# A change to a kernel

A Trainium2 kernel in raw Bass. Each change is traced through the code before it is run; then its result is given, and at the end why.

## The inputs

From the reference program:

~~~python
kernel_name = 'mk_flamingo_gated_d1_seqx_r2_ac3e38'
~~~

The reference program's inputs, by name, type and shape:

~~~text
x: float32 [2, 2048, 512]
ctx_768: float32 [2, 77, 384]
mask_BxS2_bf1: bool [2, 77]
g_xattn: float32 [1]
g_ffn: float32 [1]
L0_xattn_Wq: float32 [512, 512]
L0_xattn_Wk: float32 [384, 512]
L0_xattn_Wv: float32 [384, 512]
L0_xattn_Wo: float32 [512, 512]
L0_ffn_clip_x: float32 [1]
L0_ffn_clip_down: float32 [1]
L0_ffn_w_gate: float32 [1408, 512]
L0_ffn_w_up: float32 [1408, 512]
L0_ffn_w_down: float32 [512, 1408]
~~~

## The kernel

This version passes the check below. Parts that the changes do not touch are left out, as marked.

~~~python
from contextlib import ExitStack
import concourse.bass as bass
from concourse import mybir
F32 = mybir.dt.float32
F32R = mybir.dt.float32r
BF16 = mybir.dt.bfloat16
I8 = mybir.dt.int8
I32 = mybir.dt.int32
U8 = mybir.dt.uint8
ACT = mybir.ActivationFunctionType
ALU = mybir.AluOpType
X = mybir.AxisListType.X
RMAX = bass.bass_isa.ReduceOp.max
P = 128
B = 2
S = 2048
D = 512
KD = D // P
C = 384
KC = C // P
M = 77
H = 16
HD = D // H
HG = P // HD
NT = B * S // P
# ... lines 26 to 28 left out
HW = HH * M
GW = HG * M
KB = -(-HW // P)
VW = HD + 1
# ... lines 33 to 35 left out
NG = B * S // G
NS = 4
EPS = 1e-5
QMAX = 127.0
SCALE = HD ** -0.5
def heads_of(k):
    return P * k // M, (min(P * k + P, HW) - 1) // M
SLOT0 = [sum(heads_of(j)[1] - heads_of(j)[0] + 1 for j in range(k)) for k in range(KB + 1)]
ROWS = [min(P, HW - P * k) for k in range(KB)]
CHUNKS = [(0, 4), (4, 8), (8, 2 * KB)]
def flamingo_block(nc, x, ctx_in, mask, g_xattn, g_ffn, Wq, Wk, Wv, Wo, clip_x, clip_down,
                   w_gate, w_up, w_down, out):
    x_v = x.rearrange("b (t p) d -> p (b t) d", p=P)
# ... lines 49 to 51 left out
    with top:
        def tensors(stack):
            def sb(name, shape, dt=F32):
                return stack.enter_context(nc.sbuf_tensor("sb_" + name, shape, dt))
            def pb(name, shape, dt=F32):
                return stack.enter_context(nc.psum_tensor("ps_" + name, shape, dt))
            def sem(name):
                return stack.enter_context(nc.semaphore(name))
            return sb, pb, sem
        sb, _, sem = tensors(top)
        x1 = sb("x1", [P, NT, D])
        wgu = sb("wgu", [P, 2, KD, I], BF16)
        identf = sb("identf", [P, P])
        identb = sb("identb", [P, P], BF16)
        rs2 = sb("rs2", [P, NT])
        nb2 = sb("nb2", [P, NT])
        xmax = sb("xmax", [P, NT])
        swgu = sb("swgu", [P, 2 * KI])
        swd = sb("swd", [P, KD])
        mhalf = sb("mhalf", [P, 1])
# ... lines 72 to 78 stand in the diff
        with attn:
            sb, _, sem = tensors(attn)
            wq_hi = sb("wq_hi", [P, KD, D], F32R)
            wq_lo = sb("wq_lo", [P, KD, D], F32R)
            xT_hi = [sb(f"xT_hi{i}", [P, KD, 2 * P], F32R) for i in range(2)]
            xT_lo = [sb(f"xT_lo{i}", [P, KD, 2 * P], F32R) for i in range(2)]
# ... lines 85 to 88 left out
            k_hi = sb("k_hi", [P, B, KD, GW], F32R)
            k_lo = sb("k_lo", [P, B, KD, GW], F32R)
            vblk = sb("vblk", [P, B, 2, SLOT0[KB], VW])
            work = ExitStack()
            with work:
                sb, pb, sem = tensors(work)
                sg_e = sb("sg_e", [P, 2])
# ... lines 96 to 118 left out
                w_am = sb("w_am", [P, 1])
# ... lines 120 to 123 left out
                p_p = [pb(f"p{i}", [P, 4, P]) for i in range(2)]
                p_ob = pb("o", [P, 512])
                p_o = p_ob[:, 0:HH * VW].rearrange("p (h d) -> p h d", h=HH)
                p_y = pb("y", [P, D])
                LATE = NT - 2 * (KC + KD)
                wk_raw = x1[:, LATE:LATE + KC, :]
                wv_raw = x1[:, LATE + KC:LATE + 2 * KC, :]
                wq_raw = x1[:, LATE + 2 * KC:LATE + 2 * KC + KD, :]
                wo_raw = x1[:, LATE + 2 * KC + KD:NT, :]
                c_sb = prob[0][0:M, :, :].rearrange("p a n -> p (a n)")[:, 0:B * C]\
                    .rearrange("p (b c) -> p b c", b=B)
                cTs = prob[1][:, :, :].rearrange("p a n -> p (a n)")
# ... lines 136 to 160 stand in the diff
                l_wq = sem("l_wq")
                l_wo = sem("l_wo")
                l_v = sem("l_v")
                l_x = [sem(f"l_x{i}") for i in range(6)]
# ... lines 165 to 175 stand in the diff
                v_klo = sem("v_klo")
                v_wq = sem("v_wq")
                v_wo = sem("v_wo")
                a_tg = sem("a_tg")
                a_khi = sem("a_khi")
                a_wq = sem("a_wq")
# ... lines 182 to 192 left out
                v_zero = sem("v_zero")
# ... lines 194 to 240 left out
                def row(n):
                    return x1[:, span(n), :].rearrange("p a d -> p (a d)")
# ... lines 243 to 251 left out
                @block.sync
                def _(sp):
                    def weights(k):
                        return k.rearrange("(k p) n -> p k n", p=P)
                    def rows(w):
                        if w:
# ... lines 258 to 273 stand in the diff
                            r0, r1 = max(P * k, M * h), min(P * k + P, M * h + M, HW)
                            sp.dma_start(vblk[r0 - P * k:r1 - P * k, :, :, SLOT0[k] + h - head0, :],
                                         v_sb[r0 - M * h:r1 - M * h, :, h:H:HH, :]).then_inc(l_v, 16)
                    rows(1)
                    sp.dma_start(wo_raw, weights(Wo)).then_inc(l_wo, 16)
                    sp.dma_start(x1[:, 8:12, :], x_v[:, 8:12, :]).then_inc(l_x[3], 16)
                    for w in range(2, NW):
                        rows(w)
                @block.gpsimd
                def _(pool):
                    def deviation(n, t):
                        mv, rs, nb = mv1[t % 2], rs1[t % 2], nb1[t % 2]
                        wait(pool, v_st, n + 1)
                        wait(pool, g_nb, n)
                        wait(pool, a_xn, n - 1)
                        pool.tensor_tensor(ve[:, :], mv[:, 1:2], eps[:, :], ALU.add).then_inc(g_self, 1)
                        pool.tensor_tensor(nmean[:, :], mv[:, 0:1], minus[:, :], ALU.mult).then_inc(g_self, 1)
                        wait(pool, g_self, 3 * n + 2)
                        pool.tensor_tensor(rs[:, :], ve[:, :], mhalf[:, :], ALU.pow).then_inc(g_self, 1)
                        wait(pool, g_self, 3 * n + 3)
                        pool.tensor_tensor(nb[:, :], nmean[:, :], rs[:, :], ALU.mult).then_inc(g_nb, 1)
                    def deviation2(m):
                        wait(pool, v_st2, m + 1)
                        wait(pool, g_nb2, m)
                        pool.tensor_tensor(ve2[:, :], mvt[:, 1:2], eps[:, :], ALU.add).then_inc(g_self2, 1)
                        pool.tensor_tensor(nmean2[:, :], mvt[:, 0:1], minus[:, :], ALU.mult).then_inc(g_self2, 1)
# ... lines 300 to 302 left out
                        pool.tensor_tensor(nb2[:, span(m)], nmean2[:, :], rs2[:, span(m)], ALU.mult)\
                            .then_inc(g_nb2, 1)
                    def slot(n, t):
                        if runs(n + 5, NT):
                            deviation(n + 5, t + 5)
                        if runs(n - 3, NT):
                            deviation2(n - 3)
                        if runs(n, NW):
                            wait(pool, v_wam, n + 1)
                            wait(pool, v_wi8, n + 1)
                            wait(pool, t_wT, n)
                            pool.tensor_tensor(swgu[:, span(n)], w_am[:, :], step[:, :], ALU.mult).then_inc(g_sc, 1)
                            pool.tensor_copy(w_bf[:, :], w_i8[:, :]).then_inc(g_wbf, 1)
                    pool.memset(identf[:, :], 0.0).then_inc(g_zero, 1)
# ... lines 317 to 332 stand in the diff
                def _(act):
                    def normalise(n, t):
                        wait(act, g_nb, n + 1)
                        wait(act, t_x, n)
                        act.activation(xn[:, :], x1[:, span(n), :].rearrange("p a d -> p (a d)"), ACT.Identity,
                                       bias=nb1[t % 2][:, :], scale=rs1[t % 2][:, :]).then_inc(a_xn, 1)
                    def x_part(n, t):
                        wait(act, t_x, n + 1)
                        wait(act, t_q, n - t % 2 - 2)
                        act.copy(xT_hi[t // 2][:, :, t % 2 * P:(t % 2 + 1) * P], p_x[:, :, :]).then_inc(a_xhi, 1)
                    def q_part(m, t):
                        wait(act, t_q, m + 1)
                        wait(act, t_s, 2 * (m - t % 2) - 4)
                        act.copy(q_hi[t // 2][:, t % 2 * 2:t % 2 * 2 + 2, :], p_q[:, :, :]).then_inc(a_qhi, 1)
                    def slot(n, t):
                        if runs(n - 2, NT):
# ... lines 349 to 351 left out
                            act.copy(oT(n - 2)[0], p_x[:, :, :]).then_inc(a_ohi, 1)
                        if isinstance(n, int) and n == 1:
                            act.wait_ge(l_v, 16 * SLOT0[KB])
                        for c, (k0, k1) in enumerate(CHUNKS):
                            if c == 2 and runs(n - 4, NT):
                                wait(act, g_nb2, n - 3)
                                wait(act, v_xmax, n - 3)
                                act.activation(xabs[:, :], row(n - 4), ACT.Abs, bias=nb2[:, span(n - 4)],
                                               scale=rs2[:, span(n - 4)]).then_inc(a_abs, 1)
                            if runs(n - 1, NT):
                                wait(act, t_p, 3 * (n - 1) + c + 1)
                                wait(act, t_o, 2 * (n - 1) - (c == 0))
                                act.copy(pT[:, k0:k1, :], p_p[c % 2][:, 0:k1 - k0, :]).then_inc(a_p, 1)
                        if runs(n - 1, NW):
                            wait(act, t_wT, n)
                            w = n - 1
                            act.copy(wgu[:, span(w // KI), :, span(w % KI * P, P)]
                                     .rearrange("p a k i -> p (a k) i"),
                                     p_x[:, :, 0:P // 2].bitcast(BF16)).then_inc(a_wT, 1)
                        for half in range(2):
                            if runs(n, NT):
                                wait(act, v_sub, 2 * n + half + 1)
                                act.activation(prob[t % 2][:, half, :], prob[t % 2][:, half, :], ACT.Exp,
                                               scale=SCALE).then_inc(a_exp, 1)
                            if half == 0 and runs(n + 2, NT):
                                q_part(n + 2, (t + 2) % 4)
                        if runs(n + 4, NT):
                            x_part(n + 4, t)
                        if runs(n + 5, NT):
                            normalise(n + 5, t + 5)
                        if isinstance(n, int) and n == 1:
# ... lines 383 to 423 stand in the diff
                @block.vector
                def _(dve):
                    def stats(n):
                        dve.bn_stats(bn1[:, :], x1[:, span(n), :].rearrange("p a d -> p (a d)")).then_inc(v_bn, 1)
                    def stats_end(n, t):
                        dve.bn_aggr(mv1[t % 2][:, :], bn1[:, :]).then_inc(v_st, 1)
                    def stats_both(n):
                        wait(dve, v_st, n)
                        stats(n)
                        wait(dve, v_bn, n + 1)
                        wait(dve, g_nb, n - 1)
                        stats_end(n, n)
                    def x_part(n, t):
                        wait(dve, a_xhi, n + 1)
                        wait(dve, t_q, n - t % 2 - 2)
                        cols = slice(t % 2 * P, (t % 2 + 1) * P)
                        dve.tensor_tensor(xT_lo[t // 2][:, :, cols], p_x[:, :, :],
                                          xT_hi[t // 2][:, :, cols].bitcast(F32), ALU.subtract).then_inc(v_xlo, 1)
                    def q_part(m, t):
                        wait(dve, a_qhi, m + 1)
                        wait(dve, t_s, 2 * (m - t % 2) - 4)
                        chunks = slice(t % 2 * 2, t % 2 * 2 + 2)
                        dve.tensor_tensor(q_lo[t // 2][:, chunks, :], p_q[:, :, :],
                                          q_hi[t // 2][:, chunks, :].bitcast(F32), ALU.subtract).then_inc(v_qlo, 1)
                    def half_scores():
                        return p_s[:, :, 0:GW].rearrange("p g (h m) -> p g h m", h=HG)
                    def scores_max(n, half):
                        wait(dve, t_s, 2 * n + half + 1)
                        wait(dve, v_sub, 2 * n + half)
                        dve.tensor_reduce(smax[:, half, :].rearrange("p (g h) -> p g h", g=2), half_scores(), X,
                                          ALU.max).then_inc(v_max, 1)
                    def scores_sub(n, t, half):
                        wait(dve, v_max, 2 * n + half + 1)
                        wait(dve, t_p, 3 * (n - 1))
                        dve.tensor_tensor(
                            prob[t % 2][:, half, :].rearrange("p (g h m) -> p g h m", g=2, h=HG), half_scores(),
                            smax[:, half, :].rearrange("p (g h) -> p g h", g=2).unsqueeze(3)
                            .broadcast_to([P, 2, HG, M]), ALU.subtract).then_inc(v_sub, 1)
                    def outputs_rec(n, half):
                        wait(dve, t_o, 2 * n + half + 1)
                        wait(dve, v_o, 2 * n + half)
                        dve.reciprocal(rden[:, half, :], p_o[:, :, HD]).then_inc(v_rec, 1)
                    def outputs_norm(n, half):
                        wait(dve, v_rec, 2 * n + half + 1)
                        wait(dve, t_oT, n)
                        dve.tensor_tensor(o_sb[:, half * HH * HD:(half + 1) * HH * HD]
                                          .rearrange("p (h d) -> p h d", h=HH), p_o[:, :, 0:HD],
                                          rden[:, half, :].unsqueeze(2).broadcast_to([P, HH, HD]), ALU.mult)\
                           .then_inc(v_o, 1)
                    def out_part(m):
# ... lines 474 to 477 left out
                        dve.tensor_tensor(o_lo, p_x[:, :, :], o_hi.bitcast(F32), ALU.subtract).then_inc(v_olo, 1)
                    def slot(n, t):
# ... lines 480 to 484 left out
                        if runs(m, NT):
                            wait(dve, t_y, m + 1)
                            dve.tensor_tensor(row(m), y_bank(m), row(m), ALU.add).then_inc(v_x1, 1)
# ... lines 488 to 491 left out
                        if isinstance(n, int) and n == 0:
                            stats_both(5)
                            dve.tensor_scalar(sg_1[:, :], sg_e[:, :], 1.0, None, ALU.add).then_inc(v_sig, 1)
# ... lines 495 to 512 left out
                        if runs(n, NW):
                            wait(dve, v_wam, n + 1)
                            wait(dve, v_wi8, n)
                            dve.reciprocal(w_inv[:, :], w_am[:, :]).then_inc(v_winv, 1)
# ... lines 517 to 520 left out
                        if runs(n, NW):
                            wait(dve, v_winv, n + 1)
                            wait(dve, g_wbf, n)
                            dve.tensor_scalar(w_i8[:, :], w_in[:, :], w_inv[:, :], QMAX, ALU.mult, ALU.mult)\
# ... lines 525 to 527 left out
                        if isinstance(n, int) and n == 2:
                            dve.wait_ge(a_wo, 1)
                            dve.tensor_tensor(wo_lo[:, :, :], wo_raw, wo_hi[:, :, :].bitcast(F32),
                                              ALU.subtract).then_inc(v_wo, 1)
                        if runs(n - 4, NT):
                            wait(dve, a_abs, n - 3)
                            dve.tensor_reduce(xmax[:, span(n - 4)], xabs[:, :], X, ALU.max).then_inc(v_xmax, 1)
                        if runs(n + 2, NT):
                            q_part(n + 2, (t + 2) % 4)
                        if runs(n + 6, NT):
                            wait(dve, v_st, n + 6)
                            if isinstance(n, int) and n + 6 == 8:
                                dve.wait_ge(l_x[3], 16)
                            if isinstance(n, int) and n + 6 == 9:
                                dve.wait_ge(l_x[4], 16)
                            if isinstance(n, int) and n + 6 == NT - KD:
                                dve.wait_ge(l_x[5], 16)
# ... lines 545 to 548 left out
                        if runs(n - 1, NT):
                            outputs_norm(n - 1, 1)
                        if runs(n + 6, NT):
                            wait(dve, v_bn, n + 7)
                            wait(dve, g_nb, n + 5)
                        if runs(n + 4, NT):
# ... lines 555 to 634 stand in the diff
                    def three(o, hi, lo, rhi, rlo, first, last):
                        pe.matmul(o, hi, rhi, start=first, stop=False)
                        pe.matmul(o, hi, rlo, start=False, stop=False)
                        return pe.matmul(o, lo, rhi, start=False, stop=last)
                    def x_transpose(n):
                        wait(pe, a_xn, n + 1)
                        wait(pe, v_xlo, n)
                        for k in range(KD):
                            last = pe.transpose(p_x[:, k, :], xn[:, k * P:(k + 1) * P], identf[:, :])
                        last.then_inc(t_x, 1)
                    def queries(m, t, part):
                        if part == 0:
                            wait(pe, v_xlo, m - t % 2 + 2)
                            wait(pe, v_qlo, m)
                        g = t % 2 * 2 + part
                        cols = slice(g * P, (g + 1) * P)
                        xh, xl = xT_hi[t // 2], xT_lo[t // 2]
                        for k in range(KD):
                            last = three(p_q[:, part, :], wq_hi[:, k, cols], wq_lo[:, k, cols],
                                         xh[:, k, :], xl[:, k, :], k == 0, k == KD - 1)
                        if part:
                            last.then_inc(t_q, 1)
                    def scores(n, t, half):
# ... lines 658 to 660 left out
                        rows = slice(t % 2 * P, (t % 2 + 1) * P)
                        for i in range(2):
                            g = 2 * half + i
                            qh, ql = q_hi[t // 2][:, g, rows], q_lo[t // 2][:, g, rows]
# ... lines 665 to 667 left out
                            pe.matmul(s, qh, keys(k_hi), start=True, stop=False)
                            pe.matmul(s, qh, keys(k_lo), start=False, stop=False)
                            last = pe.matmul(s, ql, keys(k_hi), start=False, stop=True)
                        last.then_inc(t_s, 1)
                    def prob_transpose(n, t, c):
                        wait(pe, a_exp, 2 * n + (1 if c == 0 else 2))
                        wait(pe, a_p, 3 * n + (0, -1, 1)[c])
                        if isinstance(n, int) and n == 0:
                            pe.wait_ge(v_zero, 1)
                        k0, k1 = CHUNKS[c]
                        for k in range(k0, k1):
                            half, j = divmod(k, KB)
                            last = pe.transpose(p_p[c % 2][0:ROWS[j], k - k0, :],
                                                prob[t % 2][:, half, P * j:P * j + ROWS[j]], identf[:, :])
                        last.then_inc(t_p, 1)
                    def outputs(n, half):
# ... lines 684 to 686 left out
                        for j in range(KB):
                            first, end = heads_of(j)
                            rows = slice(0, ROWS[j])
# ... lines 690 to 696 left out
                    def keep_warm(times):
                        for _ in range(times):
                            last = pe.matmul(p_q[:, 0, 0:P], identf[:, :], identf[:, :], start=True, stop=True)
                        last.then_inc(t_warm, 1)
# ... lines 701 to 721 left out
                    def slot(n, t):
# ... lines 723 to 729 left out
                        if runs(n + 2, NT):
                            queries(n + 2, (t + 2) % 4, 0)
                        ending = isinstance(n, int) and NT - 2 <= n <= NT
                        if ending:
                            keep_warm(4)
# ... lines 735 to 750 left out
                        if runs(n + 2, NT):
                            queries(n + 2, (t + 2) % 4, 1)
                        if ending:
                            keep_warm(3)
                        if runs(n - 1, NT):
                            outputs(n - 1, 1)
                        if runs(n + 4, NT):
                            wait(pe, v_olo, n - 1)
                            wait(pe, a_wT, n if not isinstance(n, int) else min(n, NW))
                            x_transpose(n + 4)
                        if isinstance(n, int) and n == NT:
                            keep_warm(4)
# ... lines 763 to 799 stand in the diff
            sb, _, sem = tensors(ffn)
            wdT = sb("wdT", [P, KI, D], BF16)
            h = sb("h", [P, NS * TG, KI, P])
            hmax = sb("hmax", [P, NG * KI])
            h_out = [sem(f"h_out{i}") for i in range(NS)]
            up = ExitStack()
            with up:
# ... lines 807 to 869 left out
                def _(sp):
                    for r in range(KD):
                        sp.dma_start(wd_raw[:, r, :], w_down[r * P:(r + 1) * P, :]).then_inc(l_wd[r], 16)
                    for g in range(NG - NS):
                        sp.wait_ge(v_h, KI * (g + 1))
# ... lines 875 to 877 left out
                    for g in range(NG - NS):
                        sp.wait_ge(h_out[g], 16)
# ... lines 880 to 888 left out
                def _(act):
                    def quantise(n, t):
                        wait(act, c_xqb, n - 1)
                        act.activation(xq8[t % 2][:, :], x1[:, span(n), :].rearrange("p a d -> p (a d)"), ACT.Identity,
                                       bias=nbq[:, span(n)], scale=rsq[:, span(n)]).then_inc(a_xq8, 1)
                    def place(n, j, t):
                        wait(act, t_t, n + 1)
                        act.copy(xqT[j][:, :, t * P:(t + 1) * P], p_t[t % 2][:, 0:KD, :]).then_inc(c_xqT, 1)
                    def down_part(u):
                        c = wd_chunk(u - 1)
                        if c is not None:
# ... lines 900 to 903 left out
                            act.copy(wd_bf[c % 2][:, 0:n], wd_i8[c % 2][:, 0:n]).then_inc(a_wdb, 1)
# ... lines 905 to 911 left out
                    def group(g, j, slot):
                        for i in range(KI):
# ... lines 914 to 916 left out
                            act.activation(silu[(j * KI + i) % 2][:, :, :].rearrange("p t n -> p (t n)"), p_g[(j * KI + i) % 2][:, :], ACT.Silu,
                                           scale=sgu[:, i:i + 1]).then_inc(a_silu, 1)
# ... lines 919 to 928 left out
                    act.activation(warm[:, :], eps[:, :], ACT.Silu).then_inc(a_warm, 1)
# ... lines 930 to 935 left out
                def _(dve):
                    dve.tensor_reduce(am1[:, :], xmax[:, :], X, ALU.max).then_inc(v_am, 1)
# ... lines 938 to 943 left out
                    dve.tensor_scalar(rsq[:, :], rs2[:, :], sxi[:, :], None, ALU.mult).then_inc(v_sx, 1)
                    dve.tensor_scalar(nbq[:, :], nb2[:, :], sxi[:, :], None, ALU.mult).then_inc(v_sx, 1)
                    dve.tensor_scalar(sgu[:, :], swgu[:, :], sx[:, :], None, ALU.mult).then_inc(v_sx, 1)
                    dve.wait_ge(v_sx, 5)
                    def down_part(u):
# ... lines 949 to 957 left out
                        if k == 1:
                            dve.wait_ge(v_wd, steps)
                            dve.tensor_reduce(wd_max[:, r:r + 1], wd_am[:, r, :], X, ALU.max).then_inc(v_wd, 1)
# ... lines 961 to 964 left out
                        if k >= 2:
                            c, cols = wd_chunk(u), wd_cols(k - 2)
# ... lines 967 to 969 left out
                            dve.tensor_scalar(wd_i8[c % 2][:, 0:cols.stop - cols.start], wd_raw[:, r, cols],
                                              wd_inv[:, r:r + 1], QMAX, ALU.mult, ALU.mult).then_inc(v_wd8, 1)
                    def group(g, j, slot):
# ... lines 973 to 976 left out
                        for i in range(KI):
# ... lines 978 to 981 left out
                            dve.scalar_tensor_tensor(steps_h, p_u[(j * KI + i) % 2][:, :, :],
                                                     sgu[:, KI + i:KI + i + 1], silu[(j * KI + i) % 2][:, :, :],
                                                     ALU.mult, ALU.mult).then_inc(v_h, 1)
# ... lines 985 to 1002 left out
                def _(pe):
# ... lines 1004 to 1009 left out
                    def group(g, j, slot):
                        wait(pe, c_xqT, g * TG + TG)
                        for i in range(KI):
                            u = g * KI + i
                            for what, banks, free, done in ((0, p_g, a_silu, t_g), (1, p_u, v_h, t_u)):
# ... lines 1015 to 1019 left out
                                last.then_inc(done, 1)
# ... lines 1021 to 1038 left out
            with down:
# ... lines 1040 to 1043 left out
                spare, spare_up = [wgu[:, i, :, :].rearrange("p k i -> p (k i)").bitcast(F32) for i in range(2)]
# ... lines 1045 to 1071 left out
                def _(sp):
                    with sp.Fori(0, 2) as r:
                        for k in range(RT):
                            v = r * RT + k
                            sp.wait_ge(g_out, v + 1)
                            sp.dma_start(out_v[:, span((v + RT) % NT), :].rearrange("p a d -> p (a d)"),
                                         yd[k % NY]).then_inc(o_out[k % NY], 16)
                    for i in range(NY):
                        sp.wait_ge(o_out[i], 16 * (2 * RT // NY))
                @block.gpsimd
                def _(pool):
# ... lines 1083 to 1085 left out
                    def add(v, k):
                        pool.wait_ge(v_yd, v + KD + 1)
                        pool.tensor_tensor(yd[k], yd[k], x1[:, span((v + RT) % NT), :].rearrange("p a d -> p (a d)"),
                                           ALU.add).then_inc(g_out, 1)
# ... lines 1090 to 1095 left out
                def _(act):
                    for v in range(2 * RT):
# ... lines 1098 to 1100 left out
                        act.copy(hq[v % 4][:, :, :], h8[v % 2][:, :, :]).then_inc(a_hq, 1)
# ... lines 1102 to 1105 left out
                def _(dve):
                    dve.tensor_reduce(hm1[:, :], hmax[:, :], X, ALU.max).then_inc(v_hm, 1)
# ... lines 1108 to 1116 left out
                    def quantise(v, k):
                        wait(dve, a_hq, v - 1)
                        dve.tensor_scalar(h8[k % 2][:, :, :], h[:, k, :, :], shi[:, :], None,
                                          ALU.mult).then_inc(v_h8, 1)
# ... lines 1121 to 1127 left out
                    dve.tensor_scalar(dscale[:, :], p_d[:, :, :].rearrange("p k n -> p (k n)"), sh[:, :],
                                      tg[:, 1:2], ALU.mult, ALU.mult).then_inc(v_sh, 1)
# ... lines 1130 to 1140 left out
                    dve.tensor_tensor(yd[NY - 1], yd[NY - 1], x1[:, RT - 1, :], ALU.add).then_inc(g_out, 1)
                @block.tensor
                def _(pe):
                    def keep_warm(times):
                        for _ in range(times):
                            last = pe.matmul(p_z[3][:, :], wdT[:, 0, 0:P], wdT[:, 0, :], start=True, stop=True)
                        last.then_inc(t_warm, 1)
# ... lines 1148 to 1177 left out
    shape = inputs['x'].shape
# ... lines 1179 to 1182 left out
~~~

## The check

Each version is built for the chip and then run in the instruction-level simulator with its race detector on. The run must end, and the outputs must be finite and agree with the reference within bounds. A version can fail by a data race, a semaphore race, a deadlock, NaN or inf, wrong values, a read of memory that it has not written, or a refusal by the build. The simulator fills memory that was never written with NaN and refuses most reads of bytes that still belong to an earlier tile. The race detector takes semaphore waits and drains, with what follows from them, as order. Queue order serves between TensorE's matmuls and transposes, except in the row-tile case below; on another engine it does not order a compute instruction's write after an earlier compute instruction's read, whatever the distance. It also counts as data races, when nothing orders them, two engines on one PSUM bank and 32-partition quadrant, reads included; two matmuls from different row tiles of one tiling mode into one bank and quadrant; and two Pool instructions in which different Q7 cores both read or both write the same 16 partitions, the cores being counted from each operand's start partition. A wait on an engine's compute instruction covers its earlier compute instructions. Most reads of SBUF or PSUM bytes last written under another tensor's name are refused, padding included.

## Change 1, to the kernel above

~~~diff
--- before.py
+++ after.py
@@ -72,7 +72,6 @@
         eps = sb("eps", [P, 1])
         minus = sb("minus", [P, 1])
         step = sb("step", [P, 1])
-        gates = sb("gates", [P, 4])
         tg = sb("tg", [P, 2])
         sig = sb("sig", [P, 2])
         attn = ExitStack()
@@ -136,25 +135,33 @@
                 cT = cTs[:, 0:KC * B * M].rearrange("p (k b m) -> p k b m", k=KC, b=B)
                 cK = cTs[:, KC * B * M:2 * KC * B * M].rearrange("p (k b m) -> p k b m", k=KC, b=B)
                 spare = wgu[:, 1, :, :].rearrange("p k i -> p (k i)").bitcast(F32)
-                pick = spare[:, 5 * B * M:(5 + KC) * B * M].rearrange("p (k b m) -> p k b m", k=KC, b=B)
-                ramp_i, ramp, keep, drop, first = [
+                ramp_i, ramp, rampk, drop, pickw = [
                     spare[:, i * B * M:(i + 1) * B * M].rearrange("p (b m) -> p b m", b=B) for i in range(5)]
                 ramp_i = ramp_i.bitcast(I32)
-                small = spare[:, 8 * B * M:]
+                kc_hi, kc_lo = [spare[:, (5 + 4 * i) * B * M:(9 + 4 * i) * B * M].bitcast(F32R)
+                                .rearrange("p (b g m) -> p b g m", b=B, g=KD) for i in range(2)]
+                small = spare[:, 13 * B * M:]
                 rank, none = small[:, 0:B], small[:, B:2 * B]
-                keepT = small[0:M, 2 * B:3 * B]
-                c_0 = small[:, 3 * B:(3 + KC) * B].rearrange("p (k b) -> p k b", k=KC)
-                mask_u = small[:, P:2 * P].bitcast(U8)[:, 0:B * M].rearrange("p (b m) -> p b m", b=B)
-                maskT_u = small[0:M, 2 * P:3 * P].bitcast(U8)[:, 0:B]
+                keepT, firstT, rankT, kept = [small[0:M, (2 + i) * B:(3 + i) * B] for i in range(4)]
+                rampT_i, rampT = small[:, 6 * B:6 * B + 1].bitcast(I32), small[:, 6 * B + 1:6 * B + 2]
+                gate_row = small[0:1, 8 * B:8 * B + 4]
+                ones_row = small[0:1, P:2 * P]
+                mask_row = small[0:1, 2 * P:2 * P + B * M]
+                mask_u = small[0:1, 4 * P:5 * P].bitcast(U8)[:, 0:B * M]
                 v_sb = pT[0:M, :, :].rearrange("p a n -> p (a n)")[:, 0:B * H * VW]\
                     .rearrange("p (b h d) -> p b h d", b=B, h=H)
                 p_c = p_y[:, 0:KC * B * M].rearrange("p (k b m) -> p k b m", k=KC, b=B)
+                p_ck = p_p[0][:, :, :].rearrange("p k n -> p (k n)")[:, 0:KC * B * M]\
+                    .rearrange("p (k b m) -> p k b m", k=KC, b=B)
+                p_m = p_ob[:, 0:B * M].rearrange("p (b m) -> p b m", b=B)
+                p_mT = p_ob[0:M, 2 * P:2 * P + B]
+                p_gate = p_ob[:, 3 * P:3 * P + 4]
                 p_k = p_s[:, :, :].rearrange("p i (g n) -> p i g n", g=2)
                 p_v = [a[:, :, :].rearrange("p k n -> p (k n)") for a in p_p]
                 t_warm = sem("t_warm")
                 l_small = sem("l_small")
                 l_mask = sem("l_mask")
-                l_maskT = sem("l_maskT")
+                l_k = sem("l_k")
                 l_ctx = sem("l_ctx")
                 l_wk = sem("l_wk")
                 l_wv = sem("l_wv")
@@ -165,11 +172,18 @@
                 g_zero = sem("g_zero")
                 g_id = sem("g_id")
                 idb = sem("idb")
+                g_ramp = sem("g_ramp")
+                t_m = sem("t_m")
+                t_gate = sem("t_gate")
                 t_c = sem("t_c")
+                t_ck = sem("t_ck")
+                v_row = sem("v_row")
+                v_pick = sem("v_pick")
+                a_dummy = sem("a_dummy")
+                a_c = sem("a_c")
                 t_k = sem("t_k")
                 t_v = sem("t_v")
                 v_mask = sem("v_mask")
-                v_c = sem("v_c")
                 v_ck = sem("v_ck")
                 v_sig = sem("v_sig")
                 v_v = sem("v_v")
@@ -258,16 +272,22 @@
                             sp.wait_ge(v_wi8, w)
                         src = (w_gate if w < KI else w_up)[w % KI * P:(w % KI + 1) * P, :]
                         sp.dma_start(w_in[:, :], src).then_inc(d_w, 16)
+                    sp.dma_start(x1[:, 0:2, :], x_v[:, 0:2, :]).then_inc(l_x[0], 16)
                     sp.dma_start(c_sb, ctx_in.rearrange("b m c -> m b c")).then_inc(l_ctx, 16)
-                    sp.dma_start(x1[:, 0:2, :], x_v[:, 0:2, :]).then_inc(l_x[0], 16)
                     sp.dma_start(wk_raw, weights(Wk)).then_inc(l_wk, 16)
                     sp.dma_start(wq_raw, weights(Wq)).then_inc(l_wq, 16)
                     sp.dma_start(x1[:, 2:4, :], x_v[:, 2:4, :]).then_inc(l_x[1], 16)
                     sp.dma_start(wv_raw, weights(Wv)).then_inc(l_wv, 16)
                     sp.dma_start(x1[:, 4:8, :], x_v[:, 4:8, :]).then_inc(l_x[2], 16)
                     rows(0)
+                    sp.wait_ge(g_zero, 9)
+                    for kc, k_blk, done in ((kc_hi, k_hi, a_khi), (kc_lo, k_lo, v_klo)):
+                        sp.wait_ge(done, 1)
+                        for j in range(HG):
+                            rows_j = slice(HD * j, HD * j + HD)
+                            sp.dma_start(k_blk[rows_j, :, :, M * j:M * j + M].rearrange("p b g m -> p (b g) m"),
+                                         kc[rows_j, :, :, :].rearrange("p b g m -> p (b g) m")).then_inc(l_k, 16)
                     sp.wait_ge(v_v, 2 * B)
-                    sp.wait_ge(g_zero, 9)
                     for k in range(KB):
                         head0, head1 = heads_of(k)
                         for h in range(head0, head1 + 1):
@@ -317,16 +337,24 @@
                     pool.wait_ge(g_zero, 1)
                     pool.affine_select(out=identf[:, :], in_=identf[:, :], compare_op=ALU.not_equal, fill=1.0,
                                        base=0, pattern=[[-1, P]], channel_multiplier=1).then_inc(g_id, 1)
-                    pool.iota(ramp_i[:, :, :], [[0, B], [-1, M]], M, 0).then_inc(g_zero, 1)
+                    pool.memset(ones_row, 1.0).then_inc(g_ramp, 1)
+                    pool.memset(eps[:, :], EPS).then_inc(g_zero, 1)
+                    pool.iota(ramp_i[:, :, :], [[0, B], [-1, M]], M, 0).then_inc(g_ramp, 1)
+                    pool.iota(rampT_i, [[0, 1]], M, -1).then_inc(g_ramp, 1)
                     pool.memset(mhalf[:, :], -0.5).then_inc(g_zero, 1)
-                    pool.memset(eps[:, :], EPS).then_inc(g_zero, 1)
                     pool.memset(minus[:, :], -1.0).then_inc(g_zero, 1)
                     pool.memset(step[:, :], 1.0 / QMAX).then_inc(g_zero, 1)
+                    pool.wait_ge(g_ramp, 3)
+                    pool.tensor_copy(ramp[:, :, :], ramp_i[:, :, :]).then_inc(g_ramp, 1)
+                    pool.tensor_copy(rampT, rampT_i).then_inc(g_ramp, 1)
                     pool.memset(k_hi[:, :, :, :].bitcast(F32), 0.0).then_inc(g_zero, 1)
+                    pool.wait_ge(g_zero, 6)
+                    for n in range(2):
+                        deviation(n, n)
                     pool.memset(k_lo[:, :, :, :].bitcast(F32), 0.0).then_inc(g_zero, 1)
                     pool.memset(vblk[:, :, :, :, :], 0.0).then_inc(g_zero, 1)
-                    pool.wait_ge(g_zero, 9)
-                    for n in range(5):
+                    pool.memset(w_am[:, :], 0.0).then_inc(g_zero, 1)
+                    for n in range(2, 5):
                         deviation(n, n)
                     tile_slots(pool, slot)
                 @block.scalar
@@ -383,41 +411,38 @@
                             act.wait_ge(l_wo, 16)
                             act.copy(wo_hi[:, :, :], wo_raw).then_inc(a_wo, 1)
                             act.wait_ge(t_v, B)
-                            act.wait_ge(v_wq, 1)
+                            act.wait_ge(v_wq, KD)
                             act.dma_start(x1[:, 12:NT - KD, :], x_v[:, 12:NT - KD, :]).then_inc(l_x[4], 16)
                         if isinstance(n, int) and n == 2:
                             act.wait_ge(v_wo, 1)
                             act.dma_start(x1[:, NT - KD:NT, :], x_v[:, NT - KD:NT, :]).then_inc(l_x[5], 16)
-                    def bcast(a):
-                        return a.rearrange("(a n) -> a n", a=1).broadcast_to([P, 1])
-                    act.dma_start(mask_u[:, :, :], mask.rearrange("(a b) m -> a b m", a=1)
-                                  .broadcast_to([P, B, M])).then_inc(l_mask, 16)
-                    for b in range(B):
-                        act.dma_start(maskT_u[:, b:b + 1], mask[b:b + 1, :].rearrange("b m -> m b"))\
-                           .then_inc(l_maskT, 16)
+                    act.dma_start(mask_u, mask.rearrange("(a b) m -> a (b m)", a=1)).then_inc(l_mask, 16)
                     for i, a in enumerate((g_xattn, g_ffn, clip_x, clip_down)):
-                        act.dma_start(gates[:, i:i + 1], bcast(a)).then_inc(l_small, 16)
+                        act.dma_start(gate_row[:, i:i + 1], a.rearrange("(a n) -> a n", a=1)).then_inc(l_small, 16)
+                    act.wait_ge(g_zero, 2)
+                    act.activation(sg_e[:, 0:1], eps[:, :], ACT.Exp).then_inc(a_dummy, 1)
+                    act.wait_ge(t_c, 1)
+                    act.copy(cT, p_c).then_inc(a_c, 1)
                     normalise(0, 0)
                     x_part(0, 0)
                     normalise(1, 1)
+                    x_part(1, 1)
                     act.wait_ge(l_wq, 16)
-                    act.copy(wq_hi[:, :, :], wq_raw).then_inc(a_wq, 1)
-                    x_part(1, 1)
-                    act.wait_ge(l_small, 64)
-                    act.activation(tg[:, :], gates[:, 0:2], ACT.Tanh).then_inc(a_tg, 1)
-                    act.activation(sg_e[:, :], gates[:, 2:4], ACT.Exp, scale=-1.0).then_inc(a_tg, 1)
+                    for g in range(KD):
+                        cols = slice(g * P, (g + 1) * P)
+                        act.copy(wq_hi[:, :, cols], wq_raw[:, :, cols]).then_inc(a_wq, 1)
                     act.wait_ge(t_k, 2)
-                    act.wait_ge(g_zero, 7)
-                    for j in range(HG):
-                        for i in range(2):
-                            act.copy(k_hi[HD * j:HD * j + HD, :, 2 * i:2 * i + 2, M * j:M * j + M],
-                                     p_k[HD * j:HD * j + HD, i, :, 0:B * M]
-                                     .rearrange("p g (b m) -> p b g m", b=B)).then_inc(a_khi, 1)
+                    act.copy(kc_hi.rearrange("p b (i g) m -> p i g b m", i=2),
+                             p_k[:, :, :, 0:B * M].rearrange("p i g (b m) -> p i g b m", b=B)).then_inc(a_khi, 1)
+                    act.wait_ge(t_gate, 1)
+                    act.wait_ge(a_dummy, 1)
+                    act.activation(tg[:, :], p_gate[:, 0:2], ACT.Tanh).then_inc(a_tg, 1)
+                    act.activation(sg_e[:, :], p_gate[:, 2:4], ACT.Exp, scale=-1.0).then_inc(a_tg, 1)
                     q_part(0, 0)
                     normalise(2, 2)
-                    q_part(1, 1)
                     x_part(2, 2)
                     normalise(3, 3)
+                    q_part(1, 1)
                     x_part(3, 3)
                     normalise(4, 4)
                     tile_slots(act, slot)
@@ -555,80 +580,69 @@
                             x_part(n + 4, t)
                         if runs(n + 6, NT):
                             stats_end(n + 6, t)
-                    def self_done(k):
-                        dve.wait_ge(v_mask, k)
-                    def by_chunk(a):
-                        return a[:, :, :].unsqueeze(1).broadcast_to([P, KC, B, M])
                     dve.sem_inc(v_xmax, 1)
                     dve.wait_ge(g_id, 1)
                     dve.tensor_copy(identb[:, :], identf[:, :]).then_inc(idb, 1)
-                    dve.wait_ge(t_c, 1)
-                    dve.tensor_copy(cT, p_c).then_inc(v_c, 1)
                     dve.wait_ge(l_mask, 16)
-                    dve.wait_ge(g_zero, 2)
-                    dve.tensor_copy(keep[:, :, :], mask_u[:, :, :]).then_inc(v_mask, 1)
-                    dve.tensor_copy(ramp[:, :, :], ramp_i[:, :, :]).then_inc(v_mask, 1)
-                    self_done(2)
-                    dve.tensor_tensor(ramp[:, :, :], ramp[:, :, :], keep[:, :, :], ALU.mult).then_inc(v_mask, 1)
-                    dve.tensor_scalar(drop[:, :, :], keep[:, :, :], -1.0, 1.0, ALU.mult, ALU.add).then_inc(v_mask, 1)
-                    self_done(3)
-                    dve.tensor_reduce(rank[:, :], ramp[:, :, :], X, ALU.max).then_inc(v_mask, 1)
-                    dve.wait_ge(v_c, 1)
-                    dve.tensor_tensor(cK, cT, by_chunk(keep), ALU.mult).then_inc(v_mask, 1)
-                    self_done(5)
-                    dve.tensor_tensor(first[:, :, :], ramp[:, :, :], rank[:, :].unsqueeze(2).broadcast_to([P, B, M]),
-                                      ALU.is_equal).then_inc(v_mask, 1)
-                    dve.tensor_scalar(none[:, :], rank[:, :], 0.0, None, ALU.is_equal).then_inc(v_mask, 1)
-                    self_done(7)
-                    dve.tensor_tensor(first[:, :, :], first[:, :, :], keep[:, :, :], ALU.mult).then_inc(v_mask, 1)
-                    self_done(9)
-                    dve.tensor_tensor(pick, cT, by_chunk(first), ALU.mult).then_inc(v_mask, 1)
-                    self_done(10)
-                    dve.tensor_reduce(c_0[:, :, :], pick, X, ALU.add).then_inc(v_mask, 1)
-                    self_done(11)
-                    dve.tensor_tensor(pick, c_0[:, :, :].unsqueeze(3).broadcast_to([P, KC, B, M]), by_chunk(drop),
-                                      ALU.mult).then_inc(v_mask, 1)
-                    self_done(12)
-                    dve.tensor_tensor(cK, cK, pick, ALU.add).then_inc(v_ck, 1)
+                    dve.tensor_copy(mask_row, mask_u).then_inc(v_row, 1)
+                    dve.wait_ge(g_ramp, 5)
+                    dve.wait_ge(t_m, 1)
+                    dve.tensor_tensor(rampk[:, :, :], p_m, ramp[:, :, :], ALU.mult).then_inc(v_mask, 1)
+                    dve.tensor_copy(kept[:, :], p_mT).then_inc(v_mask, 1)
+                    dve.tensor_scalar(drop[:, :, :], p_m, -1.0, 1.0, ALU.mult, ALU.add).then_inc(v_mask, 1)
+                    dve.wait_ge(v_mask, 1)
+                    dve.tensor_reduce(rank[:, :], rampk[:, :, :], X, ALU.max).then_inc(v_mask, 1)
                     dve.wait_ge(l_x[0], 16)
                     for n in range(2):
                         stats_both(n)
-                    dve.wait_ge(l_maskT, 16 * B)
-                    dve.tensor_copy(keepT[:, :], maskT_u[:, :]).then_inc(v_mask, 1)
-                    self_done(13)
-                    dve.tensor_tensor(keepT[:, :], keepT[:, :], none[0:M, :], ALU.add).then_inc(v_mask, 1)
+                    dve.wait_ge(v_mask, 4)
+                    dve.tensor_scalar(rankT[:, :], kept[:, :], rampT[0:M, :], None, ALU.mult).then_inc(v_mask, 1)
+                    dve.tensor_scalar(none[:, :], rank[:, :], 0.0, None, ALU.is_equal).then_inc(v_mask, 1)
+                    for b in range(B):
+                        dve.tensor_scalar(pickw[0:M, b, :], identf[0:M, 0:M], kept[:, b:b + 1], None, ALU.mult)\
+                           .then_inc(v_mask, 1)
+                    dve.wait_ge(v_mask, 6)
+                    dve.tensor_tensor(firstT[:, :], rankT[:, :], rank[0:M, :], ALU.is_equal).then_inc(v_mask, 1)
+                    dve.tensor_tensor(keepT[:, :], kept[:, :], none[0:M, :], ALU.add).then_inc(v_mask, 1)
+                    dve.wait_ge(v_mask, 9)
+                    dve.tensor_tensor(firstT[:, :], firstT[:, :], kept[:, :], ALU.mult).then_inc(v_mask, 1)
+                    dve.wait_ge(v_mask, 11)
+                    for b in range(B):
+                        dve.scalar_tensor_tensor(pickw[0:M, b, :], drop[0:M, b, :], firstT[:, b:b + 1],
+                                                 pickw[0:M, b, :], ALU.mult, ALU.add).then_inc(v_pick, 1)
+                    dve.wait_ge(t_ck, 1)
+                    dve.tensor_copy(cK, p_ck).then_inc(v_ck, 1)
                     x_part(0, 0)
-                    dve.wait_ge(a_wq, 1)
-                    dve.tensor_tensor(wq_lo[:, :, :], wq_raw, wq_hi[:, :, :].bitcast(F32),
-                                      ALU.subtract).then_inc(v_wq, 1)
                     x_part(1, 1)
-                    dve.wait_ge(g_zero, 8)
-                    for j in range(HG):
-                        for i in range(2):
-                            rows, cols = slice(HD * j, HD * j + HD), slice(M * j, M * j + M)
-                            dve.wait_ge(a_khi, 2 * j + i + 1)
-                            dve.tensor_tensor(k_lo[rows, :, 2 * i:2 * i + 2, cols],
-                                              p_k[rows, i, :, 0:B * M].rearrange("p g (b m) -> p b g m", b=B),
-                                              k_hi[rows, :, 2 * i:2 * i + 2, cols].bitcast(F32),
-                                              ALU.subtract).then_inc(v_klo, 1)
+                    for g in range(KD):
+                        cols = slice(g * P, (g + 1) * P)
+                        dve.wait_ge(a_wq, g + 1)
+                        dve.tensor_tensor(wq_lo[:, :, cols], wq_raw[:, :, cols], wq_hi[:, :, cols].bitcast(F32),
+                                          ALU.subtract).then_inc(v_wq, 1)
+                    dve.wait_ge(a_khi, 1)
+                    dve.tensor_tensor(kc_lo.rearrange("p b (i g) m -> p i g b m", i=2),
+                                      p_k[:, :, :, 0:B * M].rearrange("p i g (b m) -> p i g b m", b=B),
+                                      kc_hi.bitcast(F32).rearrange("p b (i g) m -> p i g b m", i=2),
+                                      ALU.subtract).then_inc(v_klo, 1)
                     dve.wait_ge(l_x[1], 16)
                     stats_both(2)
                     q_part(0, 0)
-                    dve.wait_ge(a_tg, 2)
-                    self_done(14)
-                    for b in range(B):
+                    stats_both(3)
+                    x_part(2, 2)
+                    def values(b):
                         dve.wait_ge(t_v, b + 1)
                         dve.tensor_scalar(v_sb[:, b, :, 0:HD], p_v[b][0:M, :].rearrange("p (h d) -> p h d", h=H),
                                           tg[0:M, 0:1], keepT[:, b:b + 1], ALU.mult, ALU.mult).then_inc(v_v, 1)
                         dve.tensor_copy(v_sb[:, b, :, HD], keepT[:, b:b + 1].broadcast_to([M, H])).then_inc(v_v, 1)
-                    dve.wait_ge(v_v, 2 * B)
-                    dve.memset(p_p[1][:, 0, :], 0.0).then_inc(v_zero, 1)
-                    stats_both(3)
+                    dve.wait_ge(a_tg, 2)
+                    values(0)
                     q_part(1, 1)
-                    x_part(2, 2)
                     dve.wait_ge(l_x[2], 16)
                     stats_both(4)
                     x_part(3, 3)
+                    values(1)
+                    dve.wait_ge(v_v, 2 * B)
+                    dve.memset(p_p[1][:, 0, :], 0.0).then_inc(v_zero, 1)
                     tile_slots(dve, slot)
                 @block.tensor
                 def _(pe):
@@ -763,37 +777,63 @@
                             out_transpose(n - 1)
                         if runs(n - 2, NT):
                             project(n - 2)
-                    pe.wait_ge(g_id, 1)
-                    pe.wait_ge(l_ctx, 16)
-                    for k in range(KC):
-                        for b in range(B):
-                            last = pe.transpose(p_c[:, k, b, :], c_sb[:, b, k * P:(k + 1) * P], identf[0:M, 0:M])
-                    last.then_inc(t_c, 1)
-                    keep_warm(24)
-                    pe.wait_ge(v_ck, 1)
-                    pe.wait_ge(l_wk, 16)
-                    for g in range(KD):
+                    def keys_part(g):
                         for k in range(KC):
                             last = pe.matmul(p_k[:, g // 2, g % 2, 0:B * M], wk_raw[:, k, g * P:(g + 1) * P],
                                              cK[:, k, :, :].rearrange("p b m -> p (b m)"),
                                              start=(k == 0), stop=(k == KC - 1))
                         if g % 2:
                             last.then_inc(t_k, 1)
-                    x_transpose(0)
-                    x_transpose(1)
-                    pe.wait_ge(l_wv, 16)
-                    for b in range(B):
+                    def values_part(b):
                         for k in range(KC):
                             last = pe.matmul(p_v[b][0:M, :], cT[:, k, b, :], wv_raw[:, k, :],
                                              start=(k == 0), stop=(k == KC - 1))
                         last.then_inc(t_v, 1)
-                    pe.wait_ge(v_wq, 1)
-                    for m in range(2):
-                        queries(m, m, 0)
-                        queries(m, m, 1)
+                    pe.wait_ge(g_id, 1)
+                    keep_warm(4)
+                    pe.wait_ge(g_ramp, 1)
+                    pe.wait_ge(v_row, 1)
+                    pe.matmul(p_m.rearrange("p b m -> p (b m)"), ones_row, mask_row, start=True, stop=True)
+                    for b in range(B):
+                        last = pe.matmul(p_mT[:, b:b + 1], mask_row[:, b * M:(b + 1) * M], ones_row[:, 0:1],
+                                         start=True, stop=True)
+                    last.then_inc(t_m, 1)
+                    keep_warm(6)
+                    pe.wait_ge(l_ctx, 16)
+                    for k in range(KC):
+                        for b in range(B):
+                            last = pe.transpose(p_c[:, k, b, :], c_sb[:, b, k * P:(k + 1) * P], identf[0:M, 0:M])
+                    last.then_inc(t_c, 1)
+                    pe.wait_ge(l_small, 64)
+                    pe.matmul(p_gate, ones_row, gate_row, start=True, stop=True).then_inc(t_gate, 1)
+                    keep_warm(4)
+                    x_transpose(0)
+                    pe.wait_ge(v_pick, B)
+                    for k in range(KC):
+                        for b in range(B):
+                            last = pe.matmul(p_ck[:, k, b, :], c_sb[:, b, k * P:(k + 1) * P], pickw[0:M, b, :],
+                                             start=True, stop=True)
+                    last.then_inc(t_ck, 1)
+                    pe.wait_ge(v_ck, 1)
+                    pe.wait_ge(l_wk, 16)
+                    keys_part(0)
+                    keys_part(1)
+                    x_transpose(1)
+                    keys_part(2)
+                    keys_part(3)
+                    for part in range(2):
+                        pe.wait_ge(v_wq, part + 1)
+                        queries(0, 0, part)
                     x_transpose(2)
+                    pe.wait_ge(a_c, 1)
+                    pe.wait_ge(l_wv, 16)
+                    values_part(0)
+                    for part in range(2):
+                        pe.wait_ge(v_wq, part + 3)
+                        queries(1, 1, part)
                     x_transpose(3)
-                    pe.wait_ge(v_klo, 2 * HG)
+                    values_part(1)
+                    pe.wait_ge(l_k, 16 * 2 * HG)
                     tile_slots(pe, slot)
         ffn = ExitStack()
         with ffn:
~~~

### Trace

1. The hunks, in the diff's order.
 - Setup: `gates` goes.
 - Carving: `pick`, `keep`, `first`, `c_0`, `maskT_u` go. `rampk`, `pickw`, `kc_hi`, `kc_lo`, `kept`, `firstT`, `rankT`, `rampT`, `gate_row`, `ones_row`, `mask_row` are cut from `spare` (half of `wgu`). PSUM views appear: `p_ck` in `p_p[0]`, and `p_m`, `p_mT`, `p_gate` all in `p_ob`.
 - Semaphores: `l_k`, `g_ramp`, `t_m`, `t_gate`, `t_ck`, `v_row`, `v_pick`, `a_dummy`, `a_c` come; `l_maskT`, `v_c` go.
 - Sync: x tiles load before ctx, and eight DMAs place `kc_*` into `k_hi`/`k_lo`.
 - Pool: new memsets, two iotas and copies, deviations 0 and 1 earlier, a memset of `w_am`.
 - Scalar: one-row mask and gate loads, an early Exp, the `cT` copy, `wq_hi` in four pieces, one `kc_hi` copy, tg/sg_e from PSUM.
 - Vector: the mask chain reads PSUM; `wq_lo` in four pieces; `kc_lo`; values split.
 - Tensor: broadcast matmuls into `p_ob`, selection into `p_ck`, values interleaved with queries.

2. Pool counts. `g_zero`: identf 1, eps 2, mhalf 3, minus 4, step 5, k_hi 6, k_lo 7, vblk 8, w_am 9. ScalarE's `act.wait_ge(g_zero, 2)` therefore covers eps. Pool's wait for 6 covers eps, minus and mhalf before `deviation(0, 0)`. Sync's wait for 9 covers `k_hi`, `k_lo` and `vblk`. `g_ramp`: ones_row 1, two iotas 3, two copies 5. PE waits for 1 and DVE for 5, so each ramp has its producer. The total of nine agrees with the sync wait.

3. The DVE mask chain. `v_mask`: rampk 1, kept 2, drop 3, rank 4, rankT 5, none 6, pickw 7 and 8, firstT 9, keepT 10, firstT product 11. rank waits for 1; rankT and none follow a wait for 4; firstT's compare and keepT follow a wait for 6; the in-place product waits for 9; the `pickw` update waits for 11. Every same-engine read has a wait on its producer; the Trainium skill's Vector page says that its drain does not make such a read safe. Two-input operands start at partition 0. At most one tensor input is in PSUM (`p_m` with `ramp`). Closed.

4. Is the selection arithmetic right? `pickw[m, b, n]` is identity times kept plus drop[n] times firstT[m]; `c_sb.T @ pickw` gives the masked context with dropped columns replaced by the first kept one. `firstT` compares kept*(M-m) with the maximum M-m; both iotas give M minus the index. If nothing is kept, the multiply by kept gives zero, as the removed code did. Values agree.

5. Could the prologue deadlock? PE: t_m needs v_row, then t_c, t_gate, then `x_transpose(0)` needs a_xn 1. ScalarE gives that after a_c (t_c) and Pool's `deviation(0)`, which needs v_st 1. DVE reaches v_st after rank, needing t_m and g_ramp 5, both earlier. v_pick 2 then needs only DVE work. t_ck, v_ck and keys_part(0) and (1) follow; `x_transpose(1)` needs v_xlo 1, which DVE gives after v_ck and ScalarE's `x_part(0, 0)`. ScalarE then does `x_part(1, 1)`, wq_hi, and after t_k 2 kc_hi.

6. Continuing: queries(0) needs v_wq 1 and 2 and v_xlo 2; both come before DVE's a_khi wait. queries(1) needs v_qlo 1, available after `q_part(0, 0)`. `x_transpose(3)` needs v_xlo 3 and a_xn 4; DVE's `x_part(2, 2)` precedes its `values(0)`, and ScalarE's `normalise(3, 3)` precedes `q_part(1, 1)`. `values(1)` needs t_v 2, after `x_transpose(3)`. The last PE wait is `l_k` 16*2*4 = 128 from eight DMAs. No cycle in the printed lines.

7. PSUM banks other than `p_ob`. `p_ck` shares `p_p[0]` with `values_part(0)`: PE waits v_ck 1 after DVE's read, and only then writes values. `p_k` is read by ScalarE, then by DVE after a_khi 1. `p_c` in `p_y` is read by ScalarE's `act.copy(cT, p_c)`, and PE waits a_c 1. keep_warm writes `p_q` before any query. These close.

8. Bank `p_ob`: `pb("o", [P, 512])` is 512 fp32, exactly one 2 KiB bank. `p_m` takes columns 0 to 153, `p_mT` 256 to 257, `p_gate` 384 to 387. PE writes `p_m` and `p_mT`, and `last.then_inc(t_m, 1)`. DVE then waits `dve.wait_ge(t_m, 1)` and reads the bank three times: rampk, kept, drop. Meanwhile PE continues to `pe.matmul(p_gate, ones_row, gate_row, start=True, stop=True)`, which writes all 128 partitions of that same bank. Which wait holds that matmul until DVE's reads finish?

9. PE's waits between `t_m` and the gate matmul: `pe.wait_ge(l_ctx, 16)` and `pe.wait_ge(l_small, 64)`; keep_warm has none. l_ctx comes from sync's DMA of `c_sb`, issued behind the x1 load with no wait on DVE. l_small comes from the four gate DMAs issued at the top of ScalarE's stream, also with no wait. Neither follows from v_mask. PE's first later wait that implies those reads is `pe.wait_ge(v_pick, B)`, after the gate matmul. So a PE write and DVE reads of one bank in the same quadrants are unordered.

10. Do disjoint columns excuse it? The Trainium skill's PSUM page says engines collide by bank and quadrant, whatever the address, and the check counts it. `p_m` spans quadrants 0 to 3 and `p_gate` spans the same. Queue order on PE says nothing of DVE's progress. The slow DMA for `l_small` may separate the two in time, but time is not order to the detector. The finding stands.

11. ScalarE's read of `p_gate` is ordered: it first waits t_k 2, which follows v_ck and thus the DVE reads. The space in `spare` needs 13*154 + 640 = 2642 fp32; `I` is defined in a left-out line, so it cannot be totalled.

12. Weighing: counts, values and waits elsewhere hold. The one ordering fault is the gate matmul into `p_ob` beside DVE's reads of `p_m` and `p_mT`, present on every schedule as an unordered pair. The forecast is a data race by PSUM bank conflict. The remaining doubt is the unseen size of `spare` and whether the detector's bank test catches a pair apart in simulated time.

Verdict before the run: it fails with a data race (chance of passing: 12 in 100).

### Result

The version was refused by the build.

~~~text
ValueError: only gpsimd can initiate dmas that cast (dtypes that differ, or float32r to float32r), but attempted to cast in_=AP(tensor=SBTensorHandle(name='sb_wgu', shape=VecI64([128, 2, 4, 704]), dtype=dt.float32r, base_partition=0, manual_sbuf_range=None, manual_base_name=None, donated_from=None), offset=3586, ap=[[5632, 32], [77, 8], [1, 77]], const_val=None, runtime_checks=(), dep_tracking_offset=None) to out=AP(tensor=SBTensorHandle(name='sb_k_hi', shape=VecI64([128, 2, 4, 308]), dtype=dt.float32r, base_partition=0, manual_sbuf_range=None, manual_base_name=None, donated_from=None), offset=0, ap=[[2464, 32], [308, 8], [1, 77]], const_val=None, runtime_checks=(), dep_tracking_offset=None)
  line 1220, in kernel: flamingo_block(nc, *args)
  line 266, in flamingo_block: @block.sync
  line 288, in _: sp.dma_start(k_blk[rows_j, :, :, M * j:M * j + M].rearrange("p b g m -> p (b g) m"),
~~~

## Trying a fix

The build refuses the first `sp.dma_start` of `kc_hi` into `k_hi`: a DMA counts float32r to float32r as a cast, and only gpsimd may cast. The message's `in_` is `sb_wgu` at offset 3586, which is 2816 + 5 * 154, the start of `kc_hi`; its `out` is `sb_k_hi` at offset 0. Both are F32R, by the `bitcast(F32R)` in the carving and by the tensor's dtype. The new loop set it off; its `kc_lo` pass has the same slip. The values are already rounded, so the repair needs a byte copy: both sides viewed as F32, as the memset of `k_hi` does. That keeps the transfers on sync. Separately, steps 8 to 10 found the `p_gate` matmul unordered with DVE's reads in `p_ob`; a wait for `v_mask` 3 covers all three reads.

~~~diff
--- before.py
+++ after.py
@@ -286,6 +286,8 @@
                         for j in range(HG):
                             rows_j = slice(HD * j, HD * j + HD)
-                            sp.dma_start(k_blk[rows_j, :, :, M * j:M * j + M].rearrange("p b g m -> p (b g) m"),
-                                         kc[rows_j, :, :, :].rearrange("p b g m -> p (b g) m")).then_inc(l_k, 16)
+                            sp.dma_start(k_blk[rows_j, :, :, M * j:M * j + M].bitcast(F32)
+                                         .rearrange("p b g m -> p (b g) m"),
+                                         kc[rows_j, :, :, :].bitcast(F32)
+                                         .rearrange("p b g m -> p (b g) m")).then_inc(l_k, 16)
                     sp.wait_ge(v_v, 2 * B)
                     for k in range(KB):
@@ -806,4 +808,5 @@
                     last.then_inc(t_c, 1)
                     pe.wait_ge(l_small, 64)
+                    pe.wait_ge(v_mask, 3)
                     pe.matmul(p_gate, ones_row, gate_row, start=True, stop=True).then_inc(t_gate, 1)
                     keep_warm(4)
~~~

All eight transfers become F32 to F32 with unchanged bytes and counts. The wait for `v_mask` 3 needs only `t_m`, `g_ramp` 5 and the mask load, all free of the gate matmul, so no cycle arises. The message's shape gives half of `wgu` 2816 fp32, enough for the 2642 used. The remaining risk is what the refusal hid: the sync block comes before the other engines' blocks, whose five-dimensional `kc_hi` and `kc_lo` patterns and left-out lines the build had not reached. Chance of passing: 77 in 100.

The patched version passed the check.

The run confirms that with the F32 views the build accepts the eight DMAs and the version passes; it was not run on a chip. The copies cure the fault and give up nothing. No run tested the version with the F32 views but without the `v_mask` wait, so no run shows its need, which rests on steps 8 to 10; it gives up the overlap of the gate matmul with the DVE reads. Placing that matmul after `x_transpose(0)` would order it too.

## Why change 1 failed

The rule that decides the case is the one the message states, and the Trainium skill's page on DMA agrees: a float32r source is read as float32, so a float32r destination always casts, and a cast belongs to the software path on GpSimd. Sync uses the hardware path. The previous kernel had no such DMA; ScalarE and VectorE wrote `k_hi` and `k_lo` directly.

On a chip. The build refuses this version, so no program exists and nothing reaches a chip.

The trace in hindsight. Step 6 went wrong by omission. It counted the eight copies into `l_k` as 128, which is right, but never compared the operands' dtypes with the queue that issues them, though all of them are printed.

Steps 8 to 10 found an unordered pair in `p_ob`, the gate matmul against the DVE reads. The failing run stopped in the build, so no run shows that race; the patched version orders the pair by `pe.wait_ge(v_mask, 3)`. Step 9 named the wrong later wait: `x_transpose(0)` comes before `pe.wait_ge(v_pick, B)`, and its wait on `a_xn` already follows the DVE reads, through `g_nb` and `v_st`. It too stands after the gate matmul, so the finding holds. Step 12's forecast of a data race was false, since the build refused the version first.

Step 11 left the space in `spare` open; the message's row length settles it, and the region fits.

To carry over. When a change adds a DMA on the sync or scalar queue, check both operands' dtypes as well as shapes and counts: dtypes that differ make a cast, a float32r destination counts as one even from a float32r source, and only GpSimd may issue a DMA that casts.
